# A change to a kernel

A Trainium2 kernel in raw Bass. Each change is traced through the code before it is run; then its result is given, and at the end why.

## The inputs

From the reference program:

~~~python
kernel_name = 'mk_adaln_ffn_d2_seqx_r4_bd82c9'
~~~

The reference program's inputs, by name, type and shape:

~~~text
x: float32 [64, 64, 1024]
cond_128: float32 [64, 128]
fside_S_0: float32 [64]
L0_cond_weight: float32 [64, 16, 9]
L0_cond_c_weight: float32 [64, 128]
L0_ffn_W_base: float32 [1024, 1024]
L0_ffn_b_base: float32 [1024]
L0_ffn_W_router: float32 [8, 1024]
L0_ffn_lora_A: float32 [8, 16, 1024]
L0_ffn_lora_B: float32 [8, 1024, 16]
L1_cond_W0: float32 [128, 128]
L1_cond_b0: float32 [128]
L1_cond_W1: float32 [128, 128]
L1_cond_b1: float32 [128]
L1_cond_W2: float32 [128, 8]
L1_cond_b2: float32 [8]
L1_cond_weight: float32 [8, 64, 64, 1]
L1_cond_bias_k: float32 [8, 64]
L1_ffn_W_base: float32 [1024, 1024]
L1_ffn_b_base: float32 [1024]
L1_ffn_W_gate: float32 [8, 1024]
L1_ffn_W_thr: float32 [1024]
L1_ffn_b_thr: float32 [1]
L1_ffn_A_w: float32 [8, 16, 1024]
L1_ffn_B_w: float32 [8, 1024, 16]
~~~

## The kernel

This version passes the check below. Parts that the changes do not touch are left out, as marked.

~~~python
from contextlib import ExitStack
import concourse.bass as bass
from concourse import mybir
F32 = mybir.dt.float32
F16 = mybir.dt.float16
ALU = mybir.AluOpType
ACT = mybir.ActivationFunctionType
AX = mybir.AxisListType
P = 128
NB, CH, L = 64, 64, 1024
D = CH * 2
TILES = NB // 2
KT = L // P
PH = 8
NGRP, CG, TAPS = 4, 16, 9
NNG = 2 * NGRP
BLK = L // PH + 1
BLKP = BLK + 1
EXP, RANK = 8, 16
ER = EXP * RANK
CD, HID, NK = 128, 128, 8
# ... lines 22 to 28 stand in the diff
S_HW = 2.0 / S_W
PSUM0 = 1.0 / (S_CONV * S_W)
PSUM1 = 1.0 / S_W
TINY = 1.1754944e-38
MAX_THR = 0.125
def wait(eng, sem, n):
    if isinstance(n, int) and n <= 0:
        return
    eng.wait_ge(sem, n)
class Step:
    def __init__(self, j, off, known=None):
        self.j, self.off, self.known = j, off, known
    def tile(self, d=0):
        return self.known[self.off + d] if self.known else self.j * 2 + self.off + d
    def pair(self, d=0):
        return self.j + (self.off + d) // 2
    def slot(self, d=0):
        return (self.off + d) % 2
    def there(self, d=0):
        return self.known is not None or 0 <= self.tile(d) < TILES
    def is_tile(self, n, d=0):
        return self.known is None and self.tile(d) == n
def pipeline(eng, body, loop_to, reach):
# ... lines 52 to 54 left out
    with eng.Fori(2, loop_to) as j:
        known = {n: j * 2 + n for n in range(reach[0], reach[1] + 1)}
        for count in known.values():
            eng.compute_val(count)
        for off in (0, 1):
            body(Step(j, off, known))
    for j in range(loop_to, TILES // 2 + 1):
        for off in (0, 1):
            body(Step(j, off))
def adaln_ffn(nc, x, emb_t, fside, conv_w, cw_t, w_l0, lora_b0, b_l0, mlp_w0, mlp_b0, mlp_w1,
              mlp_b1, mlp_w2, mlp_b2, kern_w, kern_b, w_l1, lora_b1, b_l1, b_thr, out):
    with ExitStack() as ctx:
        def sb(name, shape, dt=F32, stack=ctx):
            return stack.enter_context(nc.sbuf_tensor(name, shape, dt))
        def sem(name):
            return ctx.enter_context(nc.semaphore(name))
        w0 = sb("w0", [P, KT, 2, WROW], F16)
        bh = [sb(f"b{i}h", [P, L], F16) for i in range(2)]
        bl = [sb(f"b{i}l", [P, L], F16) for i in range(2)]
        toep_h = sb("toep_h", [P, 2 * PH, CH], F16)
        toep_l = sb("toep_l", [P, 2 * PH, CH], F16)
        ctxb = sb("ctxb", [P, NB * CH])
        aggb = sb("aggb", [P, NB * CH])
        agg_t = sb("agg_t", [P, TILES, CH])
        brow = [sb(f"brow{i}", [P, L]) for i in range(2)]
        ident = sb("ident", [P, P])
        sel = sb("sel", [P, NB], F16)
        tie = sb("tie", [P, EXP, EXP])
# ... lines 83 to 89 stand in the diff
        yh = sb("yh", [P, KT, D], F16)
        yl = sb("yl", [P, KT, D], F16)
        zh = sb("zh", [P, KT, D], F16)
        zl = sb("zl", [P, KT, D], F16)
        x1 = sb("x1", [P, 2, L])
        x1h = sb("x1h", [P, L], F16)
# ... lines 96 to 102 stand in the diff
        dif = sb("dif", [P, EXP, EXP])
        gtm = sb("gtm", [P, EXP, EXP])
        rank = sb("rank", [P, EXP])
        wsel = sb("wsel", [P, EXP])
        wsum = sb("wsum", [P, 2])
        wden = sb("wden", [P, 1])
        winv = sb("winv", [P, 2])
        thr = sb("thr", [P, 1])
        hw = sb("hw", [P, ER])
        hwh = sb("hwh", [P, D], F16)
        hwl = sb("hwl", [P, D], F16)
        with ExitStack() as pre:
            kw = sb("kw", [NK, CH, CH], F32, pre)
            kb = sb("kb", [NK, CH], F32, pre)
            embt = sb("embt", [CD, NB], F32, pre)
            cwt = sb("cwt", [CD, CH], F32, pre)
            fsb = sb("fsb", [NB, CH], F32, pre)
            row32 = sb("row32", [NB, 2, CH], F32, pre)
            row16 = sb("row16", [P, 2, CH], F16, pre)
            mw0 = sb("mw0", [CD, HID], F32, pre)
            mw1 = sb("mw1", [HID, HID], F32, pre)
            mw2 = sb("mw2", [HID, NK], F32, pre)
            mb0 = sb("mb0", [HID, 1], F32, pre)
            mb1 = sb("mb1", [HID, 1], F32, pre)
            mb2 = sb("mb2", [NB, NK], F32, pre)
            h1 = sb("h1", [HID, NB], F32, pre)
            h2 = sb("h2", [HID, NB], F32, pre)
            alg = sb("alg", [NB, NK], F32, pre)
            anm = sb("anm", [NB, 1], F32, pre)
            aex = sb("aex", [NB, NK], F32, pre)
            asum = sb("asum", [NB, 1], F32, pre)
            ainv = sb("ainv", [NB, 1], F32, pre)
            att = sb("att", [NB, NK], F32, pre)
            attt = sb("attt", [NK, NB], F32, pre)
        w1 = sb("w1", [P, KT, 2, WROW], F16)
        toep = x1[:, 0, :].rearrange("p (c o) -> p c o", o=CH)
        acc = [ctx.enter_context(nc.psum_tensor(f"acc{i}", [P, L], F32)) for i in range(2)]
        mix = ctx.enter_context(nc.psum_tensor("mix", [P, L], F32))
        gat = ctx.enter_context(nc.psum_tensor("gat", [P, HALF], F32))
        hwt = ctx.enter_context(nc.psum_tensor("hwt", [P, HALF], F32))
        s_zero = sem("s_zero")
        s_const = sem("s_const")
        s_toep = sem("s_toep")
# ... lines 146 to 154 left out
        s_bcast = sem("s_bcast")
        s_bcast_out = sem("s_bcast_out")
# ... lines 157 to 160 left out
        s_agg_out = sem("s_agg_out")
        s_stage = [sem(f"s_stage{i}") for i in range(STAGES)]
        s_split_h = sem("s_split_h")
        s_split_l = sem("s_split_l")
# ... lines 165 to 170 left out
        s_y32 = sem("s_y32")
# ... lines 172 to 179 left out
        s_hth = [sem("s_hth0"), sem("s_hth1")]
        s_htl = [sem("s_htl0"), sem("s_htl1")]
        s_acc = [sem("s_acc0"), sem("s_acc1")]
        s_x1 = sem("s_x1")
        s_x1h = sem("s_x1h")
        s_x1l = sem("s_x1l")
        s_x1b = sem("s_x1b")
        s_aggh = sem("s_aggh")
        s_aggl = sem("s_aggl")
        s_z = sem("s_z")
        s_z32 = sem("s_z32")
        s_zh = sem("s_zh")
        s_zl = sem("s_zl")
        s_o = sem("s_o")
        s_out = [sem(f"s_out{i}") for i in range(2)]
        def weights(src, dst, width):
            return [(src[:, k, :], dst[:, k, 0, 0:width], dst[:, k, 1, 0:width], width) for k in range(KT)]
        lora = [(b, bh[i][:, :], bl[i][:, :], L) for i, b in enumerate((lora_b0, lora_b1))]
        first, second = weights(w_l0, w0, L + G0W), weights(w_l1, w1, L + G1W)
# ... lines 199 to 209 stand in the diff
            return tab[:, bass.ds(n * D, D)] if not isinstance(n, int) else tab[:, n * D:(n + 1) * D]
        def agg_of(h, n):
            part = agg_t[h * CH:(h + 1) * CH, bass.ds(n, 1), :] if not isinstance(n, int) else \
                agg_t[h * CH:(h + 1) * CH, n:n + 1, :]
            return part.rearrange("p a o -> p (a o)")
        def rows(ap, n):
            return ap[bass.ds(n * D, D), :] if not isinstance(n, int) else ap[n * D:(n + 1) * D, :]
        block = ctx.enter_context(nc.Block())
        @block.sync
        def _(sp):
# ... lines 220 to 236 stand in the diff
                    wait(sp, s_o, s.tile(-1))
                if s.there(3) and not s.is_tile(1, 3):
                    wait(sp, s_xb, s.tile(2))
                if s.there(2):
                    wait(sp, s_xh, s.tile(3))
                    wait(sp, s_xl, s.tile(3))
                    wait(sp, s_conv, s.tile(1))
                    for g in range(NNG):
                        sp.dma_start(xp[:, s.slot(), g, :, :].rearrange("p h b -> p (h b)"),
                                     xs[g * CG:(g + 1) * CG, s.slot(), :, :, :]
                                     .rearrange("i f h b -> i f (h b)")).then_inc(s_xp[s.slot()], 16)
                if s.is_tile(-2):
                    for n in range(STAGES, LAYER0):
                        put_stage(n)
                if s.is_tile(-1):
                    for n in range(LAYER0, LAYER0 + 3):
                        put_stage(n)
                if s.is_tile(0):
                    for n in range(LAYER0 + 3, len(pieces)):
                        put_stage(n)
                if s.there(-2):
                    sp.dma_start(rows(out, s.tile(-2)), stage[:, s.slot(), 0:L]).then_inc(s_out[s.slot()], 16)
                if s.there(3) and not s.is_tile(1, 3):
                    load_x(s.slot(3), s.tile(3))
            pipeline(sp, body, TILES // 2 - 2, (-2, 4))
            for p in range(2):
                sp.wait_ge(s_out[p], 16 * TILES // 2)
        @block.gpsimd
        def _(pool):
            for dst, src in ((mw0[:, :], mlp_w0), (mb0[:, :], mlp_b0), (mw1[:, :], mlp_w1),
                             (mb1[:, :], mlp_b1), (mw2[:, :], mlp_w2),
                             (mb2[:, :], mlp_b2.partition_broadcast(NB))):
                pool.dma_start(dst, src).then_inc(s_mlp, 16)
            nc.gpsimd.memset(sel[:, :], 0.0).then_inc(s_const, 1)
            nc.gpsimd.memset(ident[:, :], 0.0).then_inc(s_const, 1)
            pool.wait_ge(s_const, 2)
            for h in range(2):
                nc.gpsimd.affine_select(out=sel[:, :], in_=sel[:, :], compare_op=ALU.not_equal, fill=1.0,
# ... lines 275 to 279 left out
            for dst, src in ((kb[:, :], kern_b), (kw[:, :, :], kern_w)):
                pool.dma_start(dst, src).then_inc(s_kern, 16)
            for dst, src in ((bthr, b_thr), (brow[0], b_l0), (brow[1], b_l1)):
                pool.dma_start(dst[:, :], src.partition_broadcast(P)).then_inc(s_rows, 16)
            nc.gpsimd.memset(tie[:, :, :], 0.0).then_inc(s_const, 1)
            nc.gpsimd.memset(aggh[:, :], 0.0).then_inc(s_const, 1)
            nc.gpsimd.memset(aggl[:, :], 0.0).then_inc(s_const, 1)
            pool.wait_ge(s_const, 6)
            nc.gpsimd.affine_select(out=tie[:, :, :], in_=tie[:, :, :], compare_op=ALU.is_ge, fill=-TINY,
                                    base=0, pattern=[[-1, EXP], [1, EXP]], channel_multiplier=0)\
                .then_inc(s_const, 1)
            def body(s):
                if s.there(0):
                    wait(pool, s_x1, s.tile(1))
                    wait(pool, s_x1h, s.tile(1))
                    wait(pool, s_x1l, s.tile(1))
                    if s.is_tile(0):
                        pool.wait_ge(s_rows, 16 * 3)
                    nc.gpsimd.tensor_tensor(x1[:, s.slot(), :], x1[:, s.slot(), :], brow[1][:, :], ALU.add)\
                        .then_inc(s_x1b, 1)
                if s.there(2):
                    wait(pool, s_x[s.slot()], (s.pair(2) + 1) * 16)
# ... lines 302 to 307 stand in the diff
        @block.scalar
        def _(act):
# ... lines 310 to 322 stand in the diff
                for q in range(2):
                    for e in range(2):
                        src = acc[1][q * CH:(q + 1) * CH, :].rearrange("p (o b) -> p b o", b=NB)
# ... lines 326 to 333 stand in the diff
                    wait(act, s_xp[s.slot()], (s.pair() + 1) * 16 * NNG)
                for n, (src, f0, f1, b0) in enumerate(by_phase(s.slot())):
                    a = nc.scalar.activation(xs[:, s.slot(), f0:f1, 0, b0:b0 + BLK - 1], src, ACT.Copy)
                a.then_inc(s_xh, 1)
            def prelude():
                act.wait_ge(s_mlp, 16 * 6)
                act.wait_ge(s_mlp_mm, 1)
                nc.scalar.activation(h1[:, :], hwt[:, 0:NB], ACT.Gelu, bias=mb0[:, 0:1]).then_inc(s_mlp_act, 1)
                act.wait_ge(s_toep, 16 * PH)
                nc.scalar.activation(toep_h[:, :, :], toep[:, :, :], ACT.Copy, scale=S_CONV).then_inc(s_toep_h, 1)
                act.wait_ge(s_mlp_mm, 2)
# ... lines 345 to 369 stand in the diff
                if s.there(0):
                    wait(act, s_ht[0], s.tile(1))
                    nc.scalar.activation(hwh[:, :], hwt[:, 0:D], ACT.Copy, scale=S_HW).then_inc(s_hth[0], 1)
                if s.there(1):
# ... lines 374 to 390 stand in the diff
                        act.wait_ge(s_const, 8)
                    else:
                        wait(act, s_z, s.tile(0))
                    for h in range(2):
                        a = nc.scalar.activation(aggh[h * CH:(h + 1) * CH, h * CH:(h + 1) * CH],
                                                 agg_of(h, s.tile()), ACT.Copy, scale=S_AGG)
                    a.then_inc(s_aggh, 1)
# ... lines 398 to 405 stand in the diff
                                         accum_out=wsum[:, 0:1]).then_inc(s_ex[1], 1)
                    nc.scalar.activation(wsum[:, 1:2], lg[:, EXP:EXP + 1], ACT.Exp, scale=-1.0,
                                         bias=nthr[:, 0:1]).then_inc(s_ex[1], 1)
                    wait(act, s_ht[1], s.tile(0))
                    nc.scalar.activation(hwh[:, :], hwt[:, 0:D], ACT.Copy, scale=S_HW).then_inc(s_hth[1], 1)
            pipeline(act, body, TILES // 2 - 1, (-1, 4))
        @block.vector
        def _(dve):
            def low(dst, full, high, scale, done):
# ... lines 415 to 423 stand in the diff
                if n == 0:
                    dve.wait_ge(s_cond, 16 * 3)
                    nc.vector.tensor_tensor(row32[:, n, :], gat[0:NB, 128:128 + CH], fsb[:, :], ALU.add)\
                        .then_inc(s_row, 1)
                else:
                    nc.vector.tensor_copy(row32[:, n, :], gat[0:NB, 128:128 + CH]).then_inc(s_row, 1)
                dve.wait_ge(s_row, 3 * n + 1)
                nc.vector.tensor_scalar(row16[0:NB, n, :], row32[:, n, :], scale, None, ALU.mult)\
                    .then_inc(s_row, 1)
# ... lines 433 to 439 stand in the diff
                nc.vector.tensor_tensor(alg[:, :], hwt[0:NB, 256:256 + NK], mb2[:, :], ALU.add)\
                    .then_inc(s_mlp_dve, 1)
# ... lines 442 to 456 stand in the diff
                wait(dve, s_xh, s.tile(3))
                for src, f0, f1, b0 in by_phase(s.slot()):
                    a = nc.vector.tensor_tensor(xs[:, s.slot(), f0:f1, 1, b0:b0 + BLK - 1], src,
                                                xs[:, s.slot(), f0:f1, 0, b0:b0 + BLK - 1], ALU.subtract)
                a.then_inc(s_xl, 1)
            DEPTH0, DEPTH1 = 6, 9
            def gate0(s):
                t0 = s.tile() * (DEPTH0 + DEPTH1) - DEPTH1
                if s.is_tile(0):
                    t0 = 0
                wait(dve, s_g[0], s.tile(1))
                nc.vector.tensor_scalar(lg[:, 0:EXP], gat[:, ER:ER + EXP], PSUM0, None, ALU.mult)\
                    .then_inc(s_dve, 1)
                dve.wait_ge(s_dve, t0 + 1)
                nc.vector.tensor_reduce(nmax[:, :], lg[:, 0:EXP], AX.X, ALU.max, negate=True)\
                    .then_inc(s_lg[0], 1)
                wait(dve, s_ex[0], s.tile(1))
                nc.vector.tensor_tensor(dif[:, :, :], ex[:, :].unsqueeze(1).broadcast_to([P, EXP, EXP]),
                                        ex[:, :].unsqueeze(2).broadcast_to([P, EXP, EXP]), ALU.subtract)\
                    .then_inc(s_dve, 1)
                if s.is_tile(0):
# ... lines 478 to 490 left out
            def weigh(i):
                nc.vector.scalar_tensor_tensor(
                    out=hw[:, :].rearrange("p (e r) -> p e r", e=EXP),
                    in0=gat[:, 0:ER].rearrange("p (e r) -> p e r", e=EXP), scalar=winv[:, 0:1],
                    in1=wsel[:, :].unsqueeze(2).broadcast_to([P, EXP, RANK]),
                    op0=ALU.mult, op1=ALU.mult).then_inc(s_hw[i], 1)
            def gate1(s):
                t0 = s.tile() * (DEPTH0 + DEPTH1) + DEPTH0 - DEPTH1
                if not s.there(0):
# ... lines 500 to 505 left out
                    .then_inc(s_lg[1], 1)
                wait(dve, s_ex[1], s.tile(0) * 2)
                nc.vector.tensor_scalar(wsum[:, 1:2], wsum[:, 1:2], 1.0, None, ALU.add).then_inc(s_dve, 1)
                dve.wait_ge(s_dve, t0 + 2)
                nc.vector.reciprocal(winv[:, :], wsum[:, :]).then_inc(s_dve, 1)
                dve.wait_ge(s_dve, t0 + 3)
                nc.vector.tensor_scalar(thr[:, :], winv[:, 1:2], MAX_THR, None, ALU.mult).then_inc(s_dve, 1)
                dve.wait_ge(s_dve, t0 + 4)
                nc.vector.tensor_scalar(rank[:, :], ex[:, :], winv[:, 0:1], thr[:, 0:1], ALU.mult,
                                        ALU.subtract).then_inc(s_dve, 1)
                dve.wait_ge(s_dve, t0 + 5)
                nc.vector.tensor_scalar(wsel[:, :], rank[:, :], 0.0, None, ALU.max).then_inc(s_dve, 1)
                dve.wait_ge(s_dve, t0 + 6)
                nc.vector.tensor_reduce(wden[:, :], wsel[:, :], AX.X, ALU.add).then_inc(s_dve, 1)
                dve.wait_ge(s_dve, t0 + 7)
                nc.vector.scalar_tensor_tensor(out=thr[:, :], in0=wden[:, :], scalar=0.0, in1=wden[:, :],
                                               op0=ALU.is_equal, op1=ALU.add).then_inc(s_dve, 1)
                dve.wait_ge(s_dve, t0 + 8)
                nc.vector.reciprocal(winv[:, 0:1], thr[:, :]).then_inc(s_dve, 1)
# ... lines 525 to 531 stand in the diff
                    nc.vector.scalar_tensor_tensor(
                        out=act32[:, :, :], in0=mix[:, :].rearrange("p (j n) -> p j n", n=D),
# ... lines 534 to 539 stand in the diff
                    if s.is_tile(2) or s.is_tile(3):
                        dve.wait_ge(s_split_l, 2 * LAYER0)
                    if s.there(-4):
                        wait(dve, s_out[s.slot()], s.pair(-2) * 16)
                    nc.vector.scalar_tensor_tensor(out=stage[:, s.slot(), 0:L], in0=acc[1][:, :], scalar=PSUM1,
                                                   in1=x1[:, s.slot(), :], op0=ALU.mult, op1=ALU.add)\
# ... lines 546 to 551 stand in the diff
                        .then_inc(s_zl, 1)
                if s.there(2) and not s.is_tile(1, 2):
                    split_x(s)
                if s.is_tile(-2):
                    prelude()
                if s.there(0):
                    wait(dve, s_hth[0], s.tile(1))
                    low(hwl[:, :], hwt[:, 0:D], hwh[:, :], S_HW, s_htl[0])
                if s.there(1):
                    wait(dve, s_conv, s.tile(2))
                    wait(dve, s_zl, s.tile(0))
                    nc.vector.tensor_tensor(
                        y_out, conv_out,
                        row_of(ctxb, s.tile(1)).rearrange("p (g o) -> p g o", g=NNG).unsqueeze(2)
                        .broadcast_to([P, NNG, PH, CG]), ALU.add).then_inc(s_y32, 1)
                    wait(dve, s_yh, s.tile(2))
# ... lines 568 to 574 stand in the diff
                if s.there(0):
                    wait(dve, s_acc[0], s.tile(1))
                    wait(dve, s_xb, s.tile(1))
                    wait(dve, s_o, s.tile(-1))
                    if s.is_tile(0):
                        dve.wait_ge(s_toep_l, 1)
                    nc.vector.scalar_tensor_tensor(out=x1[:, s.slot(), :], in0=acc[0][:, :], scalar=PSUM0,
                                                   in1=xb[:, s.slot(), :], op0=ALU.mult, op1=ALU.add)\
                        .then_inc(s_x1, 1)
                    wait(dve, s_aggh, s.tile(1))
                    for h in range(2):
                        a = nc.vector.scalar_tensor_tensor(
                            out=aggl[h * CH:(h + 1) * CH, h * CH:(h + 1) * CH], in0=agg_of(h, s.tile()),
                            scalar=S_AGG, in1=aggh[h * CH:(h + 1) * CH, h * CH:(h + 1) * CH],
                            op0=ALU.mult, op1=ALU.subtract)
                    a.then_inc(s_aggl, 1)
                    wait(dve, s_x1h, s.tile(1))
                    nc.vector.tensor_tensor(x1l[:, :], x1[:, s.slot(), :], x1h[:, :], ALU.subtract)\
                        .then_inc(s_x1l, 1)
                if s.is_tile(0):
                    for n in range(LAYER0 + 3, 2 * LAYER0):
                        split_low(n)
                if s.there(-1):
# ... lines 598 to 606 stand in the diff
            def gates(i, ah, al, width, k):
                for n, (a, w) in enumerate(((ah, 0), (ah, 1), (al, 0))):
                    m = nc.tensor.matmul(gat[:, 0:width], a[:, k, :], (w0, w1)[i][:, k, w, :][:, L:L + width],
                                         start=(k == 0 and n == 0), stop=(k == KT - 1 and n == 2))
                return m
            def base(i, ah, al, k):
                for n, (a, w) in enumerate(((ah, 0), (ah, 1), (al, 0))):
                    for h in range(2):
                        nc.tensor.matmul(acc[i][:, h * HALF:(h + 1) * HALF], a[:, k, :],
                                         (w0, w1)[i][:, k, w, :][:, h * HALF:(h + 1) * HALF],
                                         start=(k == 0 and n == 0), stop=False)
            def lora_b(i):
                for n, (a, w) in enumerate(((hwh, bh[i]), (hwh, bl[i]), (hwl, bh[i]))):
                    for h in range(2):
                        m = nc.tensor.matmul(acc[i][:, h * HALF:(h + 1) * HALF], a[:, :],
                                             w[:, h * HALF:(h + 1) * HALF], start=False, stop=(n == 2))
                m.then_inc(s_acc[i], 1)
            def turn_hw(i):
                nc.tensor.transpose(hwt[:, 0:D], hw[:, :], ident[:, :]).then_inc(s_ht[i], 1)
            def conv(s):
                for g in range(NNG):
                    c0 = (g % NGRP) * CG
                    for n, (part, band) in enumerate(((0, toep_h), (0, toep_l), (1, toep_h))):
                        for b in range(2):
                            m = nc.tensor.matmul(mix[:, g * P:(g + 1) * P],
                                                 xp[:, s.slot(1), g, part, b:b + P],
                                                 band[:, PH * b:PH * (b + 1), c0:c0 + CG],
                                                 start=(n == 0 and b == 0), stop=(n == 2 and b == 1))
                m.then_inc(s_conv, 1)
            def mixing():
                for j in range(KT):
                    for n, (a, w) in enumerate(((x1h, aggh), (x1h, aggl), (x1l, aggh))):
                        m = nc.tensor.matmul(mix[:, j * D:(j + 1) * D], a[:, j * P:(j + 1) * P], w[:, :],
# ... lines 640 to 655 stand in the diff
                    .then_inc(s_row_mm, 1)
                pe.wait_ge(s_mlp, 16 * 6)
                nc.tensor.matmul(hwt[:, 0:NB], mw0[:, :], embt[:, :], start=True, stop=True).then_inc(s_mlp_mm, 1)
                pe.wait_ge(s_row, 3)
                pe.wait_ge(s_const, 5)
# ... lines 661 to 667 stand in the diff
            def attention():
                pe.wait_ge(s_mlp_dve, 4)
                nc.tensor.transpose(gat[0:NK, 256:256 + NB], att[:, :], ident[0:NB, 0:NB]).then_inc(s_mlp_mm, 1)
                pe.wait_ge(s_mlp_dve, 5)
                pe.wait_ge(s_kern, 16 * 2)
                nc.tensor.matmul(gat[0:NB, 128:128 + CH], attt[:, :], kb[:, :], start=True, stop=True)\
                    .then_inc(s_row_mm, 1)
# ... lines 675 to 681 stand in the diff
                    c = 32 * r + 2 * o
                    m = nc.tensor.matmul(acc[1][:, o * NB:(o + 1) * NB],
                                         kw[:, c:c + 2, :].rearrange("k a i -> k (a i)"), attt[:, :],
                                         start=True, stop=True)
                m.then_inc(s_agg, 1)
# ... lines 687 to 712 stand in the diff
                    turn_hw(0)
                if s.there(1):
                    if s.is_tile(0, 1):
                        pe.wait_ge(s_toep_l, 1)
# ... lines 717 to 726 stand in the diff
                    lora_b(0)
                if s.there(-1):
                    wait(pe, s_zh, s.tile(0))
                    wait(pe, s_zl, s.tile(0))
                    if s.is_tile(0, -1):
                        pe.wait_ge(s_split_l, 2 * LAYER0)
                    wait(pe, s_o, s.tile(-1))
                    for k in range(KT):
                        m = gates(1, zh, zl, G1W, k)
                    m.then_inc(s_g[1], 1)
                    for k in range(KT):
# ... lines 738 to 750 stand in the diff
                    lora_b(1)
            pipeline(pe, body, TILES // 2 - 1, (-1, 3))
def kernel(**inputs):
    import numpy as _np
    import concourse.bacc as _bacc
    from concourse import mybir as _mybir
    from concourse.bass_utils import run_bass_kernel_spmd as _run
    a = {k: _np.asarray(v) for k, v in inputs.items()}
    w0 = _np.concatenate([a["L0_ffn_W_base"], a["L0_ffn_lora_A"].reshape(ER, L), a["L0_ffn_W_router"]])
    w1 = _np.concatenate([a["L1_ffn_W_base"], a["L1_ffn_A_w"].reshape(ER, L), a["L1_ffn_W_gate"],
                          a["L1_ffn_W_thr"].reshape(1, L)])
    args = [
# ... lines 763 to 769 stand in the diff
        ("b_l0", a["L0_ffn_b_base"]),
        ("mlp_w0", a["L1_cond_W0"]),
        ("mlp_b0", a["L1_cond_b0"].reshape(HID, 1)),
        ("mlp_w1", a["L1_cond_W1"]),
        ("mlp_b1", a["L1_cond_b1"].reshape(HID, 1)),
        ("mlp_w2", a["L1_cond_W2"]),
        ("mlp_b2", a["L1_cond_b2"]),
        ("kern_w", a["L1_cond_weight"].reshape(NK, CH, CH)),
        ("kern_b", a["L1_cond_bias_k"]),
        ("w_l1", w1.reshape(L + G1W, KT, P).transpose(2, 1, 0)),
        ("lora_b1", a["L1_ffn_B_w"].transpose(0, 2, 1).reshape(ER, L)),
        ("b_l1", a["L1_ffn_b_base"]),
        ("b_thr", a["L1_ffn_b_thr"]),
    ]
    nc = _bacc.Bacc("TRN2", target_bir_lowering=False, num_devices=1)
    arrays, aps = {}, {}
    for name, v in args:
        v = _np.ascontiguousarray(v)
        arrays[f"{name}_dram"] = v
        aps[name] = nc.dram_tensor(f"{name}_dram", v.shape, _mybir.dt.from_np(v.dtype), kind="ExternalInput").ap()
    aps["out"] = nc.dram_tensor("out_dram", (NB * CH, L), _mybir.dt.float32, kind="ExternalOutput").ap()
    adaln_ffn(nc, **aps)
    r = _run(nc, [arrays], core_ids=[0])
    return r.results[0]["out_dram"].reshape(NB, CH, L)
~~~

## The check

Each version is built for the chip and then run in the instruction-level simulator with its race detector on. The run must end, and the outputs must be finite and agree with the reference within bounds. A version can fail by a data race, a semaphore race, a deadlock, NaN or inf, wrong values, a read of memory that it has not written, or a refusal by the build. The simulator fills memory that was never written with NaN and refuses most reads of bytes that still belong to an earlier tile. The race detector takes semaphore waits and drains, with what follows from them, as order. Queue order serves between TensorE's matmuls and transposes, except in the row-tile case below; on another engine it does not order a compute instruction's write after an earlier compute instruction's read, whatever the distance. It also counts as data races, when nothing orders them, two engines on one PSUM bank and 32-partition quadrant, reads included; two matmuls from different row tiles of one tiling mode into one bank and quadrant; and two Pool instructions in which different Q7 cores both read or both write the same 16 partitions, the cores being counted from each operand's start partition. A wait on an engine's compute instruction covers its earlier compute instructions. Most reads of SBUF or PSUM bytes last written under another tensor's name are refused, padding included.

## Change 1, to the kernel above

~~~diff
--- before.py
+++ after.py
@@ -22,7 +22,7 @@
 HALF = L // 2
 G0W, G1W = ER + EXP, ER + EXP + 1
 WROW = 1168
-STAGES = 3
+STAGES = 4
 S_CONV = 4.0
 S_W = 1024.0
 S_AGG = 64.0
@@ -83,7 +83,8 @@
         bthr = sb("bthr", [P, 1])
         nthr = sb("nthr", [P, 1])
         x_in = sb("x_in", [P, 2, L])
-        xb = sb("xb", [P, 2, L])
+        xb_all = sb("xb_all", [P, 2 * L])
+        xb = xb_all[:, :].rearrange("p (s l) -> p s l", s=2)
         xs = sb("xs", [P, 2, PH, 2, BLKP], F16)
         xp = sb("xp", [P, 2, NNG, 2, BLKP], F16)
         act32 = sb("act32", [P, KT, D])
@@ -96,7 +97,7 @@
         x1l = sb("x1l", [P, L], F16)
         aggh = sb("aggh", [P, D], F16)
         aggl = sb("aggl", [P, D], F16)
-        stage = sb("stage", [P, STAGES, WROW])
+        stage = sb("stage", [P, STAGES - 1, WROW])
         lg = sb("lg", [P, EXP + 1])
         nmax = sb("nmax", [P, 1])
         ex = sb("ex", [P, EXP])
@@ -199,11 +200,16 @@
         pieces = first + lora[:1] + second[5:] + lora[1:] + second[:5]
         LAYER0 = KT + 1
         CLEAR = LAYER0 + 4
+        slots = [n % STAGES if n < LAYER0 else n % (STAGES - 1) for n in range(len(pieces))]
+        LAST_IN_XB = max(n for n in range(len(pieces)) if slots[n] == STAGES - 1)
+        def staged(n):
+            width = pieces[n][3]
+            return stage[:, slots[n], 0:width] if slots[n] < STAGES - 1 else xb_all[:, 0:width]
+        def landed(eng, n):
+            eng.wait_ge(s_stage[slots[n]], 16 * slots[0:n + 1].count(slots[n]))
         def by_phase(slot):
             v = x_in[:, slot, :].rearrange("p (b f) -> p f b", f=PH)
             return ((v[:, PH // 2:PH, :], 0, PH // 2, 1), (v[:, 0:PH // 2, :], PH // 2, PH, 0))
-        def bcast_acc(n):
-            return acc[n % 2 if n < 4 else 1]
         conv_out = mix[:, :].rearrange("p (g c o) -> p g c o", g=NNG, c=PH)
         y_out = act32[:, :, :].rearrange("p c (g o) -> p g c o", g=NNG)
         def row_of(tab, n):
@@ -220,17 +226,19 @@
             def load_x(slot, n):
                 sp.dma_start(x_in[:, slot, :], rows(x, n)).then_inc(s_x[slot], 16)
             def put_stage(n):
-                sp.wait_ge(s_split_h, n - STAGES + 1)
-                sp.wait_ge(s_split_l, n - STAGES + 1)
-                src, _, _, width = pieces[n]
-                sp.dma_start(stage[:, n % STAGES, 0:width], src).then_inc(s_stage[n % STAGES], 16)
-            load_x(0, 0)
+                before = [m for m in range(n) if slots[m] == slots[n]]
+                if before:
+                    sp.wait_ge(s_split_h, before[-1] + 1)
+                    sp.wait_ge(s_split_l, before[-1] + 1)
+                sp.dma_start(staged(n), pieces[n][0]).then_inc(s_stage[slots[n]], 16)
             for dst, src in ((embt, emb_t), (cwt, cw_t)):
                 sp.dma_start(dst[:, :], src).then_inc(s_cond, 16)
             sp.dma_start(fsb[:, :], fside.partition_broadcast(NB)).then_inc(s_cond, 16)
-            sp.wait_ge(s_zero, 1)
+            load_x(0, 0)
             for f in range(PH):
-                sp.dma_start(toep[f:P:PH, PH - 1 - f:PH - 1 - f + TAPS, :], conv_w).then_inc(s_toep, 16)
+                sp.dma_start(toep[f:P:PH, :, :], conv_w[:, f:f + 2 * PH, :]).then_inc(s_toep, 16)
+            for n in range(STAGES):
+                put_stage(n)
             load_x(1, 1)
             def body(s):
                 if s.there(-2):
@@ -302,6 +310,8 @@
                     wait(pool, s_x1, s.tile(1))
                     if s.is_tile(0, 2):
                         pool.wait_ge(s_rows, 16 * 3)
+                        pool.wait_ge(s_split_h, LAST_IN_XB + 1)
+                        pool.wait_ge(s_split_l, LAST_IN_XB + 1)
                     nc.gpsimd.tensor_tensor(xb[:, s.slot(), :], x_in[:, s.slot(), :], brow[0][:, :], ALU.add)\
                         .then_inc(s_xb, 1)
             pipeline(pool, body, TILES // 2 - 1, (1, 4))
@@ -310,13 +320,12 @@
             def split_high(n):
                 if n == CLEAR:
                     act.wait_ge(s_agg, 2)
-                _, dst, _, width = pieces[n]
-                act.wait_ge(s_stage[n % STAGES], 16 * (n // STAGES + 1))
-                nc.scalar.activation(dst, stage[:, n % STAGES, 0:width], ACT.Copy, scale=S_W).then_inc(s_split_h, 1)
+                landed(act, n)
+                nc.scalar.activation(pieces[n][1], staged(n), ACT.Copy, scale=S_W).then_inc(s_split_h, 1)
             def rows_out(n):
                 act.wait_ge(s_bcast, n + 1)
-                k = n % 4
-                nc.scalar.activation((ctxb, aggb)[n // 4][:, k * L:(k + 1) * L], bcast_acc(n)[:, :], ACT.Copy)\
+                k = n // 2
+                nc.scalar.activation((ctxb, aggb)[n % 2][:, k * L:(k + 1) * L], acc[1][:, :], ACT.Copy)\
                     .then_inc(s_bcast_out, 1)
             def agg_out(r):
                 act.wait_ge(s_agg, r + 1)
@@ -326,8 +335,6 @@
                         a = nc.scalar.activation(agg_t[e * CH:(e + 1) * CH, :, 32 * r + q:32 * r + 32:2],
                                                  src[:, e:NB:2, :], ACT.Copy)
                 a.then_inc(s_agg_out, 1)
-            for n in range(STAGES):
-                act.dma_start(stage[:, n, 0:pieces[n][3]], pieces[n][0]).then_inc(s_stage[n], 16)
             def split_x(s):
                 wait(act, s_x[s.slot()], (s.pair(2) + 1) * 16)
                 if s.there(0):
@@ -345,25 +352,27 @@
                 nc.scalar.activation(h2[:, :], gat[:, 0:NB], ACT.Gelu, bias=mb1[:, 0:1]).then_inc(s_mlp_act, 1)
                 rows_out(0)
                 split_high(0)
+                split_high(1)
                 act.wait_ge(s_mlp_dve, 2)
                 nc.scalar.activation(aex[:, :], alg[:, :], ACT.Exp, bias=anm[:, 0:1], accum_out=asum[:, 0:1])\
                     .then_inc(s_mlp_act, 1)
-                rows_out(1)
-                split_high(1)
-                rows_out(2)
-                split_high(2)
-                rows_out(3)
+                for n in range(2, 5):
+                    split_high(n)
             def body(s):
-                if s.there(-1):
+                def z_high():
                     wait(act, s_z32, s.tile(0))
                     nc.scalar.activation(zh[:, :, :], act32[:, :, :], ACT.Copy).then_inc(s_zh, 1)
+                if s.there(-1) and not s.is_tile(1):
+                    z_high()
                 if s.there(0):
                     wait(act, s_lg[0], s.tile(1))
                     nc.scalar.activation(ex[:, :], lg[:, 0:EXP], ACT.Exp, bias=nmax[:, 0:1])\
                         .then_inc(s_ex[0], 1)
+                if s.is_tile(1):
+                    z_high()
                 if s.there(2) and not s.is_tile(1, 2):
                     if s.is_tile(0, 2):
-                        act.wait_ge(s_zero, 3)
+                        act.wait_ge(s_zero, 2)
                     split_x(s)
                 if s.is_tile(-2):
                     prelude()
@@ -374,17 +383,16 @@
                     wait(act, s_y32, s.tile(2))
                     nc.scalar.activation(yh[:, :, :], act32[:, :, :], ACT.Copy).then_inc(s_yh, 1)
                 if s.is_tile(-1):
-                    for n in range(3, LAYER0):
+                    for n in range(5, LAYER0):
                         split_high(n)
                         if n == 5:
                             split_x(s)
-                        if n >= 5:
-                            rows_out(n - 1)
+                        if n == 6:
+                            rows_out(1)
                     agg_out(0)
+                    agg_out(1)
                     for n in range(LAYER0, LAYER0 + 3):
                         split_high(n)
-                        if n == LAYER0:
-                            agg_out(1)
                 if s.there(0):
                     if s.is_tile(0):
                         act.wait_ge(s_agg_out, 2)
@@ -398,8 +406,12 @@
                     wait(act, s_x1, s.tile(1))
                     nc.scalar.activation(x1h[:, :], x1[:, s.slot(), :], ACT.Copy).then_inc(s_x1h, 1)
                 if s.is_tile(0):
+                    rows_out(2)
+                    rows_out(3)
                     for n in range(LAYER0 + 3, 2 * LAYER0):
                         split_high(n)
+                    for n in range(4, 8):
+                        rows_out(n)
                 if s.there(-1):
                     wait(act, s_lg[1], s.tile(0))
                     nc.scalar.activation(ex[:, :], lg[:, 0:EXP], ACT.Exp, bias=nmax[:, 0:1],
@@ -415,9 +427,8 @@
                 return nc.vector.scalar_tensor_tensor(out=dst, in0=full, scalar=scale, in1=high,
                                                       op0=ALU.mult, op1=ALU.subtract).then_inc(done, 1)
             def split_low(n):
-                _, high, dst, width = pieces[n]
                 dve.wait_ge(s_split_h, n + 1)
-                low(dst, stage[:, n % STAGES, 0:width], high, S_W, s_split_l)
+                low(pieces[n][2], staged(n), pieces[n][1], S_W, s_split_l)
             def split_rows(n):
                 dve.wait_ge(s_row_mm, n + 1)
                 scale = (S_CONV, 1.0)[n]
@@ -433,7 +444,6 @@
                 dve.wait_ge(s_row, 3 * n + 2)
                 low(row16[NB:P, n, :], row32[:, n, :], row16[0:NB, n, :], scale, s_row)
             def prelude():
-                split_rows(0)
                 dve.wait_ge(s_toep_h, 1)
                 low(toep_l[:, :, :], toep[:, :, :], toep_h[:, :, :], S_CONV, s_toep_l)
                 dve.wait_ge(s_mlp_mm, 3)
@@ -442,15 +452,17 @@
                 dve.wait_ge(s_mlp_dve, 1)
                 nc.vector.tensor_reduce(anm[:, :], alg[:, :], AX.X, ALU.max, negate=True).then_inc(s_mlp_dve, 1)
                 split_low(0)
+                split_low(1)
                 dve.wait_ge(s_mlp_act, 3)
                 nc.vector.reciprocal(ainv[:, :], asum[:, :]).then_inc(s_mlp_dve, 1)
                 dve.wait_ge(s_mlp_dve, 3)
                 nc.vector.tensor_scalar(att[:, :], aex[:, :], ainv[:, 0:1], None, ALU.mult).then_inc(s_mlp_dve, 1)
-                split_low(1)
+                split_low(2)
                 dve.wait_ge(s_mlp_mm, 4)
                 nc.vector.tensor_copy(attt[:, :], gat[0:NK, 256:256 + NB]).then_inc(s_mlp_dve, 1)
                 split_rows(1)
-                split_low(2)
+                split_low(3)
+                split_low(4)
                 dve.wait_ge(s_rows, 16 * 3)
                 nc.vector.tensor_scalar(nthr[:, :], bthr[:, :], -1.0, None, ALU.mult).then_inc(s_nthr, 1)
             def split_x(s):
@@ -525,7 +537,7 @@
                 dve.wait_ge(s_dve, t0 + 9)
                 weigh(1)
             def body(s):
-                if s.there(-1):
+                def z_add():
                     wait(dve, s_z, s.tile(0))
                     if s.there(0):
                         wait(dve, s_yl, s.tile(1))
@@ -534,6 +546,8 @@
                         scalar=1.0 / S_AGG,
                         in1=row_of(aggb, s.tile(-1)).unsqueeze(1).broadcast_to([P, KT, D]),
                         op0=ALU.mult, op1=ALU.add).then_inc(s_z32, 1)
+                if s.there(-1) and not s.is_tile(1):
+                    z_add()
                 if s.there(-2):
                     wait(dve, s_acc[1], s.tile(-1))
                     wait(dve, s_x1b, s.tile(-1))
@@ -546,6 +560,8 @@
                         .then_inc(s_o, 1)
                 if s.there(0):
                     gate0(s)
+                if s.is_tile(1):
+                    z_add()
                 if s.there(-1):
                     wait(dve, s_zh, s.tile(0))
                     nc.vector.tensor_tensor(zl[:, :, :], act32[:, :, :], zh[:, :, :], ALU.subtract)\
@@ -568,7 +584,7 @@
                     nc.vector.tensor_tensor(yl[:, :, :], act32[:, :, :], yh[:, :, :], ALU.subtract)\
                         .then_inc(s_yl, 1)
                 if s.is_tile(-1):
-                    for n in range(3, LAYER0 + 3):
+                    for n in range(5, LAYER0 + 3):
                         split_low(n)
                         if n == 5:
                             split_x(s)
@@ -598,9 +614,9 @@
                     gate1(s)
                     wait(dve, s_hth[1], s.tile(0))
                     low(hwl[:, :], hwt[:, 0:D], hwh[:, :], S_HW, s_htl[1])
-            nc.vector.memset(toep[:, :, :], 0.0).then_inc(s_zero, 1)
-            for slot in range(2):
-                nc.vector.memset(xs[:, slot, :, :, :], 0.0).then_inc(s_zero, 1)
+            for b0, b1 in ((0, 1), (BLK - 1, BLKP)):
+                nc.vector.memset(xs[:, :, :, :, b0:b1], 0.0).then_inc(s_zero, 1)
+            split_rows(0)
             pipeline(dve, body, TILES // 2 - 1, (-1, 4))
         @block.tensor
         def _(pe):
@@ -640,16 +656,23 @@
                                              start=(n == 0), stop=(n == 2))
                 m.then_inc(s_z, 1)
             def spread(n):
-                if n >= 4:
+                if n >= 1:
                     pe.wait_ge(s_bcast_out, n)
-                elif n >= 2:
-                    pe.wait_ge(s_bcast_out, n - 1)
+                if n == 2:
+                    pe.wait_ge(s_agg_out, 2)
                 for b in range(16):
-                    k = 16 * (n % 4) + b
-                    m = nc.tensor.matmul(bcast_acc(n)[:, b * CH:(b + 1) * CH],
-                                         sel[:, k:k + 1].broadcast_to([P, P]), row16[:, n // 4, :],
+                    k = 16 * (n // 2) + b
+                    m = nc.tensor.matmul(acc[1][:, b * CH:(b + 1) * CH],
+                                         sel[:, k:k + 1].broadcast_to([P, P]), row16[:, n % 2, :],
                                          start=True, stop=True)
                 m.then_inc(s_bcast, 1)
+            def mix_channels(s, d=0):
+                wait(pe, s_x1h, s.tile(1 + d))
+                wait(pe, s_x1l, s.tile(1 + d))
+                wait(pe, s_aggl, s.tile(1 + d))
+                if s.there(1):
+                    wait(pe, s_y32, s.tile(2 + d))
+                mixing()
             def prelude():
                 pe.wait_ge(s_cond, 16 * 3)
                 nc.tensor.matmul(gat[0:NB, 128:128 + CH], embt[:, :], cwt[:, :], start=True, stop=True)\
@@ -661,7 +684,6 @@
                 pe.wait_ge(s_mlp_act, 1)
                 nc.tensor.matmul(gat[:, 0:NB], mw1[:, :], h1[:, :], start=True, stop=True).then_inc(s_mlp_mm, 1)
                 spread(0)
-                spread(1)
                 pe.wait_ge(s_mlp_act, 2)
                 nc.tensor.matmul(hwt[0:NB, 256:256 + NK], h2[:, :], mw2[:, :], start=True, stop=True)\
                     .then_inc(s_mlp_mm, 1)
@@ -675,7 +697,7 @@
                 pe.wait_ge(s_row, 6)
             def aggregate(r):
                 if r == 0:
-                    pe.wait_ge(s_bcast_out, 8)
+                    pe.wait_ge(s_bcast_out, 2)
                 else:
                     pe.wait_ge(s_agg_out, r)
                 for o in range(16):
@@ -687,26 +709,30 @@
             def body(s):
                 if s.is_tile(-1):
                     prelude()
+                    attention()
                 if s.there(0):
                     wait(pe, s_yh, s.tile(1))
                     wait(pe, s_yl, s.tile(1))
                     if s.is_tile(0):
-                        pe.wait_ge(s_bcast_out, 4)
                         for k in range(KT):
                             pe.wait_ge(s_split_h, k + 1)
                             pe.wait_ge(s_split_l, k + 1)
                             m = gates(0, yh, yl, G0W, k)
                             base(0, yh, yl, k)
-                            if 2 <= k < 6:
-                                spread(k + 2)
-                            elif k >= 6:
-                                aggregate(k - 6)
+                            if k == 3:
+                                spread(1)
+                            if k in (5, 7):
+                                aggregate((k - 5) // 2)
                         m.then_inc(s_g[0], 1)
                         pe.wait_ge(s_split_l, LAYER0)
                     else:
                         for k in range(KT):
                             m = gates(0, yh, yl, G0W, k)
                         m.then_inc(s_g[0], 1)
+                        if s.is_tile(1):
+                            mix_channels(s, -1)
+                            for n in range(4, 8):
+                                spread(n)
                         for k in range(KT):
                             base(0, yh, yl, k)
                     wait(pe, s_hw[0], s.tile(1))
@@ -717,10 +743,6 @@
                     wait(pe, s_xp[s.slot(1)], (s.pair(1) + 1) * 16 * NNG)
                     wait(pe, s_z32, s.tile(0))
                     conv(s)
-                if s.is_tile(-1):
-                    spread(2)
-                    spread(3)
-                    attention()
                 if s.there(0):
                     wait(pe, s_hth[0], s.tile(1))
                     wait(pe, s_htl[0], s.tile(1))
@@ -738,13 +760,11 @@
                         base(1, zh, zl, k)
                     wait(pe, s_hw[1], s.tile(0))
                     turn_hw(1)
-                if s.there(0):
-                    wait(pe, s_x1h, s.tile(1))
-                    wait(pe, s_x1l, s.tile(1))
-                    wait(pe, s_aggl, s.tile(1))
-                    if s.there(1):
-                        wait(pe, s_y32, s.tile(2))
-                    mixing()
+                if s.is_tile(0):
+                    spread(2)
+                    spread(3)
+                elif s.there(0):
+                    mix_channels(s)
                 if s.there(-1):
                     wait(pe, s_hth[1], s.tile(0))
                     wait(pe, s_htl[1], s.tile(0))
@@ -763,7 +783,7 @@
         ("x", a["x"].reshape(NB * CH, L)),
         ("emb_t", a["cond_128"].T),
         ("fside", a["fside_S_0"]),
-        ("conv_w", a["L0_cond_weight"].transpose(1, 2, 0)),
+        ("conv_w", _np.pad(a["L0_cond_weight"].transpose(1, 2, 0), ((0, 0), (PH - 1, PH - 1), (0, 0)))),
         ("cw_t", a["L0_cond_c_weight"].T),
         ("w_l0", w0.reshape(L + G0W, P, PH)[:, :, ::-1].transpose(1, 2, 0)),
         ("lora_b0", a["L0_ffn_lora_B"].transpose(0, 2, 1).reshape(ER, L)),
~~~

### Trace

1. The hunks in order.
 - `STAGES` 3→4, so `s_stage` has four semaphores.
 - `xb_all` [P,2048] replaces `xb`, which becomes a view. `stage` stays at 3 slots.
 - `slots`, `LAST_IN_XB`, `staged` and `landed` are new; `bcast_acc` goes.
 - SP: `put_stage` waits per slot, `toep` loads from padded weights, and four stages are loaded from SP.
 - Pool: waits on the splits before the first `xb` write.
 - ACT: `rows_out` uses `acc[1]` only, with even n to `ctxb` and odd n to `aggb`. Its calls are spread over tiles -2 to 0; `z_high` moves at tile 1.
 - DVE: `split_rows(0)` is hoisted, the split positions move, `z_add` moves at tile 1, and the memsets shrink to the `xs` edges.
 - PE: `spread` uses `row16[:, n % 2, :]` and `acc[1]`. `spread(1)` runs at tile 0, k=3; 2 and 3 at the end of tile 0; 4..7 at tile 1. `aggregate` waits for `s_bcast_out` 2, `attention` moves up, and `mix_channels` moves for tile 0.
 - Host: `conv_w` is padded by 7 on each side.

2. Padded taps. There are 7+9+7 = 23 rows, and `conv_w[:, f:f + 2 * PH, :]` ends at 7+16 = 23. Row m holds tap f+m-7, so tap t lands at m = 7-f+t, the old place. All 16 rows of every partition are written, so the removed `toep` memset and its `s_zero` wait are not missed.

3. Do the `xs` edge memsets cover enough? BLK=129 and BLKP=130. Columns 0, 128 and 129 are zeroed. Phases 0..3 are filled at 1..128 and phases 4..7 at 0..127. Every column is covered, and the overlapping data writes follow `act.wait_ge(s_zero, 2)`. The two increments match the 2.

4. Stage slots by hand. For n=0..8 the slots are 0,1,2,3,0,1,2,3,0; for 9..17 they are 0,1,2,0,1,2,0,1,2. `LAST_IN_XB` is 7. `landed(4)` waits s_stage[0]≥32, and `put_stage(4)` first waited for splits≥1, so two DMAs never share a semaphore in flight. `put_stage(8)` waits 5, `put_stage(9)` waits 9, `put_stage(10)` waits 6. Width 1160 fits 2048. `xb_all` is one tensor name, so Pool's later use is not a foreign read, and Pool waits for 8 splits on both engines.

5. Does that Pool wait close a cycle? SP at tile -1 waits s_xb≥1, hence splits 0..7. Pieces 4..8 are issued by SP at tile -2, needing s_xh≥1 and s_xl≥1 from `split_x`, which precedes the preludes, and splits up to 5 (n=0..4 in the preludes). Splits 5..7 at tile -1 wait only on those loads and on y32 of tile 0, whose conv needs tile 0's xp. No cycle appears.

6. `attention` before `conv`. Its `s_mlp_dve` 4 and 5 need split_low 0..2 only. The y add of tile 0 reads `ctxb` chunk 0 from `rows_out(0)`; DVE had waited `s_mlp_act` 3, an ACT instruction after `rows_out(0)`, so that read is ordered.

7. `acc[1]`. `spread(n)` waits `s_bcast_out` n. `aggregate(0)` waits 2, `aggregate(1)` waits agg_out 1, `spread(2)` waits agg_out 2. ACT gives `rows_out(1)` after split 6 and agg_out(0) after split 8, while PE reaches k=7 with splits 0..7. Both orders hold.

8. Who still owns `row16` when the late spreads read it? `row16` is allocated in `pre`, which closes before `w1 = sb("w1", ...)`. Per partition, counted from the start of `pre`: `kw` 16384, `kb` to 16640, `embt` to 16896, `cwt` to 17152, `fsb` to 17408, `row32` to 17920, so `row16` lies at 17920..18176. One k of `w1` is 2×1168×2 = 4672 bytes. k=3 starts at 14016; its low half starts at 16352 and is written for 1161×2 = 2322 bytes, to 18674. If `w1` takes over the released space, `row16` lies wholly inside the low half of `w1[:, 3]`. The wait `if n == CLEAR: act.wait_ge(s_agg, 2)` bears the reuse out: CLEAR=13 is exactly the first piece of `second[:5]`, k=0..4, while k=5 starts at 23360, past the end of `pre` at about 20 KB.

9. Which instruction overwrites it? Pieces 13..17 are `w1` k=0..4, so piece 16 is k=3. Its low half is `split_low(16)` on DVE at tile 0, under `for n in range(LAYER0 + 3, 2 * LAYER0)`. Before the change all eight spreads preceded the aggregations, through `pe.wait_ge(s_bcast_out, 8)`, so `s_agg` 2 covered the last reads of `row16`. Now that wait is 2, and `s_agg` 2 covers only spreads 0 and 1.

10. Are spreads 2 and 3 ordered before the overwrite? PE issues them at the end of tile 0, and ACT runs `rows_out(2)` and `rows_out(3)` before `split_high(12)`. `split_low(16)` waits s_split_h≥17, later on ACT. These two are covered.

11. Spreads 4..7? PE at tile 1 issues `spread(4)` after the gates and `mix_channels(s, -1)`. It waits s_bcast_out≥4, which is `rows_out(3)`, before all of splits 12..17. The other waits up to there are yh and yl≥2, x1h, x1l and aggl≥1, and y32≥2, all issued before `split_low(12)`. `pe.wait_ge(s_split_l, 2 * LAYER0)` comes later in the tile. In the other direction, DVE's chain to `split_low(16)` goes through `split_high(16)`, which ACT issues before `rows_out(4)`, the first ACT wait on `spread(4)`. Neither direction is ordered: PE reads `row16[:, 0, :]` and DVE writes the same bytes as `w1`.

12. `spread(5)` waits s_bcast_out≥5, that is `rows_out(4)`, after `split_high(17)` in ACT's queue. So spreads 5..7 follow splits high 13..17 and would read `w1` contents in place of `row16` once `split_low(16)` has landed. That would give a foreign read, or wrong `ctxb` and `aggb` rows for tiles 16..31.

13. Which shows first? `spread(4)` needs `rows_out(3)` and some short matmuls. `split_low(16)` needs five ACT splits of about 1160 elements, at 0.83 ns each by the Trainium skill's ScalarE page, plus loads that wait on earlier splits. So `spread(4)` most likely reads first, and the DVE write then meets an unordered earlier read. The stale read follows at spreads 5..7.

14. The remaining moves, briefly. At tile 1 `gate0` precedes `z_add` on DVE, and ACT's `ex` precedes `z_high`, so conv's wait on z32≥1 after hw[0]≥2 can be met. ACT blocks in `rows_out(4..7)` at tile 0 while PE needs only tile-0 products to reach them. No deadlock there.

15. Forecast: the late spreads read `row16` from storage that `w1` takes over, with only `s_agg` 2 guarding the takeover. The unordered pair `spread(4)` against `split_low(16)` exists on every schedule, so a data race is expected first; a refused read of `row16` bytes held by `w1` is the second candidate.

Verdict before the run: it fails with a data race (chance of passing: 4 in 100).

### Result

The version failed with a data race.

~~~text
RaceCondition: Single-core race (core 0)
WRITE(w1) without proper synchronization with prior op READ(row16) which is PE instruction #341, but this WRITE is only synchronized with PE instructions through #277.
Prior Instruction I-1851 :  PE Matmult out=[dt.float32@acc1_set+960:[[1024, 128], [1, 64]]] in=[dt.float16@row16_set:[[128, 128], [1, 64]], dt.float16@sel_set+47:[[64, 128], [0, 128]]] start_tensor_calc=True stop_tensor_calc=True tile_size=(128, 128) tile_position=(0, 0)  update:S[s_bcast]++1
Current Instruction I-827 : DVE TensorScalarPtr wait:S[s_split_h]>=17 out=[dt.float16@w1_set+8176:[[18688, 128], [1, 1161]]] in=[dt.float32@stage_set+1168:[[3504, 128], [1, 1161]], 1024, dt.float16@w1_set+7008:[[18688, 128], [1, 1161]]] op0=AluOpType.mult reverse0=False op1=AluOpType.subtract reverse1=False apply_transpose=False is_tensor_scalar_addr=False is_scalar_tensor_tensor=True is_tensor_tensor_scan=False negate_second_output=False  update:S[s_split_l]++1
~~~

## Trying a fix

Steps 8, 9 and 11 found it: PE #341, with `sel` offset 47 and `acc1` offset 960, is the last matmul of `spread(4)`; the DVE write at `w1` offset 8176 is `split_low(16)`. `row16` must outlive `pre`; waits there would need the late `rows_out` calls moved.

~~~diff
--- before.py
+++ after.py
@@ -113,4 +113,5 @@
         hwh = sb("hwh", [P, D], F16)
         hwl = sb("hwl", [P, D], F16)
+        row16 = sb("row16", [P, 2, CH], F16)
         with ExitStack() as pre:
             kw = sb("kw", [NK, CH, CH], F32, pre)
@@ -120,5 +121,4 @@
             fsb = sb("fsb", [NB, CH], F32, pre)
             row32 = sb("row32", [NB, 2, CH], F32, pre)
-            row16 = sb("row16", [P, 2, CH], F16, pre)
             mw0 = sb("mw0", [CD, HID], F32, pre)
             mw1 = sb("mw1", [HID, HID], F32, pre)
~~~

With `row16` on the outer stack, `w1` cannot share its bytes, so spreads 2 to 7 read intact rows. The cost is 256 bytes per partition; the printed tensors then come to about 211,400 against about 212,800 usable. `pre` shrinks, and its remaining tensors still end below `w1` k=5 and have their last reads before `s_agg` 2. The main risk is a second race among the moved `acc[1]` users, though their waits look complete. Chance of passing: 86 in 100.

The patched version passed the check.

The pass confirms that `row16`, with its own storage, no longer meets `split_low(16)`, and that no second race among the `acc[1]` users was hidden behind the first. The patch cures the fault and adds no wait; it gives up 256 bytes per partition outside the reused space and keeps the late spreads. The try is too strong where it says that `row16` must outlive `pre` and that waits would need the late `rows_out` calls moved. That holds for a wait on ACT at `CLEAR`, which would block the `rows_out` calls queued behind it. By the printed code, a DVE wait for `s_bcast` 8 just before `split_low(16)` would also order the reads with no call moved: `spread(7)` needs ACT to pass `split_high(17)`, whose load needs the low splits only up to 14 (not run). The patched version was not run on a chip.

## Why change 1 failed

The deciding rule comes from code and message: bytes reused by another engine need a wait covering their last read. Before the change, `aggregate(0)` waited `s_bcast_out` 8, so `if n == CLEAR: act.wait_ge(s_agg, 2)` covered all eight spreads. A chip could be harmed too: the Trainium skill's architecture page says engines order each other only through semaphores. `spread(5)` to `spread(7)`, behind `rows_out(4)`, would likely multiply by weights (not run).

The trace in hindsight. Steps 8 to 11 decided it: the overlap, the weakened `s_agg` 2, and no order between `spread(4)` and `split_low(16)`.

Step 5 is false: splits 5..7 "wait only on those loads and on y32 of tile 0". On ACT, split 7 also queues behind `split_x(s)` and `rows_out(1)`, the latter needing `spread(1)`; no cycle follows.

Step 12 is false in "wrong `ctxb` and `aggb` rows for tiles 16..31": spreads 5 and 7 fill `aggb` for tiles 16..31, but of spreads 5..7 only spread 6 fills `ctxb`, tiles 24..31.

Step 8's "If `w1` takes over the released space" was a guess, settled by the message. The refused read that step 15 names second is absent from the patched version, since `row16` shares no bytes there.

To carry over. When a change delays reads of a buffer whose space a later tensor reuses, recount what the reuse guard's semaphore still covers, and check each moved reader against the new tenant's first write on the same bytes.
